# A change to a kernel

A Trainium2 kernel in raw Bass. Each change is traced through the code before it is run; then its result is given, and at the end why.

## The reference

~~~python
import numpy as np
import jax
import jax.numpy as jnp
def _softmax(x, axis=-1):
    return jax.nn.softmax(x, axis=axis)
def _gelu(x):
    return jax.nn.gelu(x, approximate=True)
def _silu(x):
    return jax.nn.silu(x)
def _sigmoid(x):
    return jax.nn.sigmoid(x)
def _layernorm(x, axis=-1, eps=1e-05):
    m = jnp.mean(x, axis=axis, keepdims=True)
    v = jnp.var(x, axis=axis, keepdims=True)
    return (x - m) / jnp.sqrt(v + eps)
def _scatter_add(tgt, idx, src, axis=0):
    return tgt.at[idx].add(src)
def _segment_sum(src, seg, n):
    return jax.ops.segment_sum(src, seg, n)
kernel_name = 'mk_macaron_d1_jaxref_r4_4d23a0'
def setup_inputs(seed: int=0):
    np.random.seed(seed)
    _w = jnp.asarray
    def _L0_attn_setup():
        import jax, jax.numpy as jnp
        import numpy as np
        EPS = 1e-08
        key = jax.random.key(seed)
        k0, k1, k2, k3 = jax.random.split(key, 4)
        B, S, D = (8, 512, 256)
        scale = 1.0 / np.sqrt(D)
        x = jax.random.normal(k0, (B, S, D), dtype=jnp.float32)
        Wq = jax.random.normal(k1, (D, D), dtype=jnp.float32) * scale
        Wk = jax.random.normal(k2, (D, D), dtype=jnp.float32) * scale
        Wv = jax.random.normal(k3, (D, D), dtype=jnp.float32) * scale
        return {'x': x, 'Wq': Wq, 'Wk': Wk, 'Wv': Wv}
    _L0_attn_in = _L0_attn_setup()
    def _L0_ffn_setup():
        import jax, jax.numpy as jnp
        import numpy as np
        D_MODEL = 256
        H_SHARED = 512
        H_ROUTED = 256
        N_EXPERTS = 8
        TOP_K = 2
        key = jax.random.key(seed)
        ks = jax.random.split(key, 8)
        B, T = (2, 512)
        sc_d = 1.0 / np.sqrt(D_MODEL)
        sc_hs = 1.0 / np.sqrt(H_SHARED)
        sc_hr = 1.0 / np.sqrt(H_ROUTED)
        return {'x': jax.random.normal(ks[0], (B, T, D_MODEL), dtype=jnp.float32), 'router_w': jax.random.normal(ks[1], (N_EXPERTS, D_MODEL), dtype=jnp.float32) * sc_d, 'router_bias': jnp.zeros((N_EXPERTS,), dtype=jnp.float32), 'sw1': jax.random.normal(ks[2], (D_MODEL, H_SHARED), dtype=jnp.float32) * sc_d, 'sw3': jax.random.normal(ks[3], (D_MODEL, H_SHARED), dtype=jnp.float32) * sc_d, 'sw2': jax.random.normal(ks[4], (H_SHARED, D_MODEL), dtype=jnp.float32) * sc_hs, 'ew1': jax.random.normal(ks[5], (N_EXPERTS, D_MODEL, H_ROUTED), dtype=jnp.float32) * sc_d, 'ew2': jax.random.normal(ks[6], (N_EXPERTS, H_ROUTED, D_MODEL), dtype=jnp.float32) * sc_hr}
    _L0_ffn_in = _L0_ffn_setup()
    _d = {'L0_attn_x': _L0_attn_in['x'], 'L0_attn_Wq': _L0_attn_in['Wq'], 'L0_attn_Wk': _L0_attn_in['Wk'], 'L0_attn_Wv': _L0_attn_in['Wv'], 'L0_ffn_router_w': _L0_ffn_in['router_w'], 'L0_ffn_router_bias': _L0_ffn_in['router_bias'], 'L0_ffn_sw1': _L0_ffn_in['sw1'], 'L0_ffn_sw3': _L0_ffn_in['sw3'], 'L0_ffn_sw2': _L0_ffn_in['sw2'], 'L0_ffn_ew1': _L0_ffn_in['ew1'], 'L0_ffn_ew2': _L0_ffn_in['ew2']}
    _x0 = _d['L0_attn_x']
    _d['L0_attn_x'] = jax.random.normal(jax.random.fold_in(jax.random.key(seed), 1), (8, 1024, 256), dtype=_x0.dtype)
    del _x0
    return _d
def reference(L0_attn_x, L0_attn_Wq, L0_attn_Wk, L0_attn_Wv, L0_ffn_router_w, L0_ffn_router_bias, L0_ffn_sw1, L0_ffn_sw3, L0_ffn_sw2, L0_ffn_ew1, L0_ffn_ew2):
    def _L0_attn_ref(x, Wq, Wk, Wv):
        import jax, jax.numpy as jnp
        import numpy as np
        EPS = 1e-08
        D = x.shape[-1]
        q = jnp.einsum('bsd,ed->bse', x, Wq)
        k = jnp.einsum('bsd,ed->bse', x, Wk)
        v = jnp.einsum('bsd,ed->bse', x, Wv)
        fk = jnp.fft.rfft(k, axis=-1)
        fk = fk / (jnp.abs(fk) + EPS)
        fq = jnp.fft.rfft(q, axis=-1)
        fq = fq / (jnp.abs(fq) + EPS)
        fv = jnp.fft.rfft(v, axis=-1)
        fkv = jnp.cumsum(fk * fv, axis=-2)
        values_hat = jnp.fft.irfft(fkv * jnp.conj(fq), n=D, axis=-1)
        return x + values_hat
    def _L0_ffn_ref(x, router_w, router_bias, sw1, sw3, sw2, ew1, ew2):
        import jax, jax.numpy as jnp
        import numpy as np
        D_MODEL = 256
        H_SHARED = 512
        H_ROUTED = 256
        N_EXPERTS = 8
        TOP_K = 2
        B, T, C = x.shape
        xf = x.reshape(-1, C)
        shared_out = jax.nn.silu(xf @ sw1) * (xf @ sw3) @ sw2
        s = jax.nn.sigmoid((xf @ router_w.T).astype(jnp.float32))
        sel_scores = s + router_bias.astype(jnp.float32)
        _, topk_idx = jax.lax.top_k(sel_scores, TOP_K)
        s_sel = jnp.take_along_axis(s, topk_idx, axis=1)
        denom = s_sel.sum(axis=1, keepdims=True)
        gates = jnp.where(denom > 1e-09, s_sel / (denom + 1e-09), 1.0 / TOP_K).astype(x.dtype)
        one_hot = jax.nn.one_hot(topk_idx, N_EXPERTS, dtype=x.dtype)
        comb = jnp.einsum('nke,nk->ne', one_hot, gates)
        h = jax.nn.gelu(jnp.einsum('nd,edh->neh', xf, ew1), approximate=False)
        y = jnp.einsum('neh,ehd->ned', h, ew2)
        routed_out = jnp.einsum('ned,ne->nd', y, comb)
        return (shared_out + routed_out).reshape(B, T, C)
    x = L0_attn_x
    x = x + 0.5 * _L0_ffn_ref(_layernorm(x, axis=-1), L0_ffn_router_w, L0_ffn_router_bias, L0_ffn_sw1, L0_ffn_sw3, L0_ffn_sw2, L0_ffn_ew1, L0_ffn_ew2)
    x = x + _L0_attn_ref(_layernorm(x, axis=-1), L0_attn_Wq, L0_attn_Wk, L0_attn_Wv)
    x = x + 0.5 * _L0_ffn_ref(_layernorm(x, axis=-1), L0_ffn_router_w, L0_ffn_router_bias, L0_ffn_sw1, L0_ffn_sw3, L0_ffn_sw2, L0_ffn_ew1, L0_ffn_ew2)
    return x
_drawn_inputs = setup_inputs
def setup_inputs(seed=0):
    import zlib
    import numpy as np
    out = dict(_drawn_inputs(seed))
    spreads = {'L0_ffn_router_bias': (0.0, 0.1)}
    factors = {}
    for name, (base, spread) in spreads.items():
        noise = np.random.default_rng([zlib.crc32(name.encode()), seed]).standard_normal(out[name].shape)
        drawn = base * np.exp(spread * noise) if base else spread * noise
        out[name] = jnp.asarray(drawn.astype(out[name].dtype))
    for name, factor in factors.items():
        out[name] = (out[name] * factor).astype(out[name].dtype)
    return out
~~~

## The kernel

This version passes the check below. Parts that the changes do not touch are left out, as marked.

~~~python
from contextlib import ExitStack
import numpy as np
import concourse.bass as bass
from concourse import mybir
F32 = mybir.dt.float32
F32R = mybir.dt.float32r
BF16 = mybir.dt.bfloat16
I32 = mybir.dt.int32
ALU = mybir.AluOpType
ACT = mybir.ActivationFunctionType
AX = mybir.AxisListType
P = 128
B, S, D = 8, 1024, 256
TOKENS = B * S
TILES = TOKENS // P
J = 4
CH = TILES // J
N = J * P
KD = D // P
FS = 512
M = FS // P
E, TOPK = 8, 2
HR = 256
CAP = TOKENS + P
ROW = D + 8
LISTS = TOPK * E
RB = TILES + E - 2
BLOCKS = TOPK * RB
PAIRS = BLOCKS // 2
HALF = PAIRS // 2
SPARE = E * P
RS = E * CAP + SPARE
TRASH = LISTS * P + TOPK * SPARE
TURNS = [(PAIRS - i + 3) // 4 for i in range(4)]
LN_EPS, FFT_EPS, GATE_EPS = 1e-5, 1e-8, 1e-9
NF = D // 2
NW = D + 2
DVE_A, DVE_T = 76, 43
C_ID, C_TRI, C_ONE, C_RESE, C_RESJ = 0, 128, 256, 384, 416
C_BASE, C_ONE8, C_THR, C_BLK, C_END = 480, 496, 504, 568, 568 + BLOCKS
def constants():
# ... lines 42 to 60 left out
    w[0] = 1.0 / D
    inv = np.concatenate([w * np.cos(ang.T), -w * np.sin(ang.T)]).astype(np.float32)
    tok = (p[:, None] + P * np.arange(TILES)[None, :]).astype(np.float32)
    fill = np.zeros((TRASH, ROW), np.float32)
    fill[:, D] = TOKENS + np.arange(TRASH)
    sign = ((1.0 - 2.0 * (np.arange(D) % 2)) / D).astype(np.float32).reshape(1, D)
    return {"c_main": c, "c_sign": sign, "c_fwd": fwd, "c_inv": inv, "c_tok": tok, "c_fill": fill}
class Tally:
    def __init__(self, eng, sem):
        self.eng, self.sem, self.n, self.reg = eng, sem, 0, 0
    def link(self, ins):
        self.n += 1
        ins.then_inc(self.sem, 1)
    def settle(self):
        self.eng.wait_ge(self.sem, self.reg + self.n)
def run_steps(eng, step, lo, a, b, hi, unroll, tally=None, per_turn=0):
    for s in range(lo, a):
        step(s, s % unroll, s // unroll)
    n0 = tally.n if tally else 0
    if b == a:
        for s in range(b, hi):
            step(s, s % unroll, s // unroll)
        return
    with eng.Fori(0, (b - a) // unroll) as i:
        if tally:
            tally.reg = i * per_turn
        for u in range(unroll):
            step(i * unroll + (a + u), (a + u) % unroll, i + a // unroll)
    if tally:
        assert tally.n - n0 == per_turn, (tally.n - n0, per_turn)
        tally.reg = 0
        tally.n = n0 + per_turn * ((b - a) // unroll)
    for s in range(b, hi):
        step(s, s % unroll, s // unroll)
def inside(c, n):
    return not isinstance(c, int) or 0 <= c < n
def atleast(eng, sem, value):
    if not isinstance(value, int) or value > 0:
        eng.wait_ge(sem, value)
def build(nc, x, wq, wk, wv, rw, rb, sw1, sw3, sw2, ew1, ew2, c_main, c_fwd, c_inv, c_tok, c_fill, c_sign, out):
    ctx = ExitStack()
    with ctx:
        def sb(name, shape, dt):
            return ctx.enter_context(nc.sbuf_tensor(name, shape, dt))
        def sem(name):
            return ctx.enter_context(nc.semaphore(name))
        lists = nc.dram_tensor("lists", (TOPK * RS, ROW), F32, kind="Internal").ap()
        sums = [nc.dram_tensor(f"sums{i}", (TOKENS + TRASH, D), F32, kind="Internal").ap() for i in range(2)]
        X = sb("X", [P, TILES, D], F32)
        EW = {(w, h): sb(f"ew{w}_{h}", [P, E * KD * HR], F32R) for w in (1, 2) for h in "hl"}
        cst = sb("cst", [P, C_END], F32)
        tok = sb("tok", [P, TILES], F32)
# ... lines 113 to 115 left out
        table = sb("table", [1, 2 * BLOCKS + LISTS], I32)
# ... lines 117 to 123 left out
        ident = cst[:, C_ID:C_ID + P]
# ... lines 125 to 130 left out
        def place(phase, name, shape, dt, at=None):
            size = int(np.prod(shape[1:])) * (2 if dt == BF16 else 4)
            if at is None:
                at = cursor.get(phase, 0)
                cursor[phase] = (at + size + 31) // 32 * 32
            where[name] = at
            assert at + size <= region_size, (phase, name, at + size, region_size)
            return nc.alloc_sbuf_tensor_at(f"{phase}_{name}", shape, dt, offset=region_at + at)
        where = {}
        SW = {(w, h): place("a", f"sw{w}{h}", [P, 2 * FS], F32R) for w in (1, 3, 2) for h in "hl"}
        RW = {h: place("a", f"rw{h}", [P, KD, E], F32R) for h in "hl"}
        rows = place("a", "rows", [P, 2, J, ROW], F32)
        XT = {h: place("a", f"xt{h}", [P, 2, KD, N], F32R) for h in "hl"}
        U = {h: place("a", f"u{h}", [P, M, N], F32R) for h in "hl"}
        gate_u = place("a", "gate_u", [P, 2, N], F32)
        prob = place("a", "prob", [P, J, E], F32)
        small = place("a", "small", [P, 15, J, E], F32)
        slots = place("a", "slots", [P, 2, 2, J], I32)
        inc_b = place("a", "inc_b", [P, 2, LISTS, J], BF16)
        raw_sw = {1: place("w", "raw_sw1", [P, 2 * FS], F32, where["rows"]),
# ... lines 151 to 156 left out
        XB = place("b", "xb", [P, 4, 2, ROW], F32)
        XBT = {h: place("b", f"xbt{h}", [P, 2, KD, 2, P], F32R) for h in "hl"}
        HB = place("b", "hb", [P, 2, 2, HR], F32)
        HT = {h: place("b", f"ht{h}", [P, 2, KD, 2, P], F32R) for h in "hl"}
        YB = place("b", "yb", [P, 4, 2, D], F32)
        goal = place("b", "goal", [P, 4, 2], I32)
        over = place("b", "over", [1, LISTS, TILES], F32)
        past = place("b", "past", [1, 2, BLOCKS, E], F32)
        line = place("b", "line", [1, 6, BLOCKS], F32)
        WF = {h: place("t", f"wf{h}", [P, KD, 3, NW], F32R) for h in "hl"}
        WI = {h: place("t", f"wi{h}", [P, 2, D], F32R) for h in "hl"}
        sign = place("t", "sign", [1, D], F32R)
        XN = place("t", "xn", [P, J, D], F32)
        XA = {h: place("t", f"xa{h}", [P, KD, N], F32R) for h in "hl"}
        FK = place("t", "fk", [P, 2, N], F32)
        PR = place("t", "pr", [P, 2, N], F32)
        FQ = place("t", "fq", [P, 2, N], F32)
        RN = place("t", "rn", [P, 2, N], F32)
        CUM = place("t", "cum", [P, 2, N], F32)
        ny = place("t", "ny", [P, 96], F32)
        PN = {h: place("t", f"pn{h}", [1, J, P], F32R) for h in "hl"}
        PQ = place("t", "pq", [P, 2, N], F32)
        PS = place("t", "ps", [P, 2, N], F32, where["rn"])
        KV = place("t", "kv", [P, 2, N], F32, where["fq"])
        VH = {h: place("t", f"vh{h}", [P, 2, N], F32R) for h in "hl"}
# ... lines 182 to 185 left out
        bank = ctx.enter_context(nc.psum_tensor("bank", [P, 8, 512], F32))
        def apart(eng):
            eng.sem_inc(s_passed, 1)
# ... lines 189 to 191 left out
        s_spare, s_mat, s_mps, s_mhi, s_mlo = sem("spare_rows"), sem("mat_in"), sem("mat_ps"), sem("mat_hi"), sem("mat_lo")
        s_x = [sem("x_in0"), sem("x_in1")]
        s_var, s_rstd = sem("var_ok"), sem("rstd_ok")
        s_xn, s_tps, s_xh, s_xl = sem("xn_ok"), sem("xt_ps"), sem("xt_h"), sem("xt_l")
        s_logit, s_prob, s_mask, s_rank, s_slot = (sem("logits"), sem("prob_ok"), sem("mask_ok"), sem("rank_ps"),
                                                   sem("slots_ok"))
        s_hps, s_sig, s_u, s_uh, s_ul = sem("h_ps"), sem("sig_ok"), sem("u_ok"), sem("u_hi"), sem("u_lo")
        s_ops, s_xout, s_scat, s_gated = sem("o_ps"), sem("x_out"), sem("scattered"), sem("gates_ok")
        s_table, s_tail = sem("table_ok"), sem("tail_rows")
        s_xb = [sem(f"xb_in{i}") for i in range(4)]
        s_bps, s_bh, s_bl, s_mm1, s_gelu = sem("xb_ps"), sem("xb_h"), sem("xb_l"), sem("h1_ps"), sem("gelu_ok")
        s_hT, s_hh, s_hl, s_yps, s_yok = sem("ht_ps"), sem("ht_h"), sem("ht_l"), sem("y_ps"), sem("y_ok")
        s_ysc = [sem(f"y_out{i}") for i in range(4)]
        s_txn, s_add, s_atp, s_ah, s_al = sem("a_xn"), sem("a_added"), sem("a_xt_ps"), sem("a_xt_h"), sem("a_xt_l")
# ... lines 206 to 209 left out
        s_nkv, s_nsum, s_npq, s_nt, s_nh, s_nl = (sem("nyq_kv"), sem("nyq_sum"), sem("nyq_pq"), sem("nyq_t"),
                                                  sem("nyq_h"), sem("nyq_l"))
        s_qinv, s_qn, s_ps, s_aps, s_aout = sem("q_inverse"), sem("q_norm"), sem("ps_ok"), sem("a_ps"), sem("a_out")
        s_base, s_store = sem("base_out"), sem("stored")
        s_dve, s_pool = sem("dve_chain"), sem("pool_chain")
        x_d = x.rearrange("b s d -> (b s) d").rearrange("(t p) d -> p t d", p=P)
        out_d = out.rearrange("b s d -> (b s) d").rearrange("(t p) d -> p t d", p=P)
        sums_d = [a[0:TOKENS, :].rearrange("(t p) d -> p t d", p=P) for a in sums]
        YW = [32 * n for n in TURNS]
        block = ctx.enter_context(nc.Block())
        @block.sync
        def _(sp):
            sp.dma_start(cst[:], c_main).then_inc(s_const, 16)
            sp.dma_start(tok[:], c_tok).then_inc(s_const, 16)
            def shared_weights():
                sp.dma_start(raw_rw[:], rw).then_inc(s_raw, 16)
# ... lines 226 to 233 left out
                sp.dma_start(raw_ew[i + 1][:].rearrange("p e k n -> p (e k) n"),
                             src.rearrange("e (k p) n -> p (e k) n", p=P)).then_inc(s_raw_e[i], 16)
            for r in range(TOPK):
                sp.dma_start(lists[r * RS + E * CAP:(r + 1) * RS, :],
                             c_fill[LISTS * P + r * SPARE:LISTS * P + (r + 1) * SPARE, :]).then_inc(s_spare, 16)
            for i in range(2):
                sp.dma_start(sums[i][TOKENS:TOKENS + TRASH, :], c_fill[:, 0:D]).then_inc(s_spare, 16)
            def load_x(c, par, half):
                atleast(sp, s_x[par], half * 16)
                sp.dma_start(X[:, bass.ds(c * J, J), :], x_d[:, bass.ds(c * J, J), :]).then_inc(s_x[par], 16)
            run_steps(sp, load_x, 0, 2, CH, CH, 2)
            def store_base(layer):
                def step(c, par, half):
                    sp.wait_ge(s_xout, c * 2 + (2 * CH * layer + 2))
                    sp.dma_start(sums_d[layer][:, bass.ds(c * J, J), :],
                                 X[:, bass.ds(c * J, J), :]).then_inc(s_base, 16)
                run_steps(sp, step, 0, 2, CH, CH, 2)
            def phase_b(layer):
                sp.wait_ge(s_table, layer + 1)
                for i in range(LISTS):
                    end = sp.value_load(table[0:1, 2 * BLOCKS + i:2 * BLOCKS + i + 1], min_val=0,
                                        max_val=(TOPK - 1) * RS + (E - 1) * CAP + TOKENS)
                    sp.dma_start(lists[bass.ds(end, P), :], c_fill[i * P:(i + 1) * P, :]).then_inc(s_tail, 16)
                sp.wait_ge(s_tail, LISTS * 16 * (layer + 1))
                sp.wait_ge(s_spare, 64)
                sp.wait_ge(s_scat, 2 * J * 16 * CH * (layer + 1))
                p0 = PAIRS * layer
                def step(n, slot, q):
                    atleast(sp, s_yok, n + (p0 - 3) if not isinstance(n, int) or n >= 4 else 0)
                    for blk in range(2):
                        row = sp.value_load(table[0:1, bass.ds(n * 2 + blk, 1)], min_val=0, max_val=TOPK * RS - P)
                        sp.dma_start(XB[:, slot, blk, :], lists[bass.ds(row, P), :]).then_inc(s_xb[slot], 16)
                run_steps(sp, step, 0, 4, PAIRS - 2, PAIRS, 4)
            def results_in(layer):
                for i in range(4):
                    sp.wait_ge(s_ysc[i], YW[i] * (layer + 1))
            store_base(0)
            phase_b(0)
            results_in(0)
            def load_sums(c, par, half):
                sp.wait_ge(s_x[par], half * 16 + 16 * CH // 2)
                sp.dma_start(X[:, bass.ds(c * J, J), :], sums_d[0][:, bass.ds(c * J, J), :]).then_inc(s_x[par], 16)
            run_steps(sp, load_sums, 0, 2, 2, 2, 2)
            for i, src in enumerate((wk, wv, wq)):
                sp.dma_start(raw_w[i][:], src.rearrange("(k p) n -> p k n", p=P)).then_inc(s_mat, 16)
# ... lines 279 to 281 left out
            run_steps(sp, load_sums, 2, 2, CH, CH, 2)
            sp.wait_ge(s_aout, 2 * CH)
            shared_weights()
            store_base(1)
            phase_b(1)
            results_in(1)
            for i in range(8):
                sp.dma_start(out_d[:, i * 8:(i + 1) * 8, :], sums_d[1][:, i * 8:(i + 1) * 8, :]).then_inc(s_store, 16)
            sp.wait_ge(s_store, 16 * 8)
        @block.gpsimd
        def _(pool):
            ch = Tally(pool, s_pool)
# ... lines 294 to 302 left out
            def phase_a(layer):
                g0, v0 = CH * layer, 2 * CH * layer
                def step(s, par, half):
                    if inside(s + 3, CH):
                        rstd_of(1 - par, s + (v0 + 4))
                    if inside(s + 1, CH):
                        c, g, q = s + 1, s + (g0 + 1), 1 - par
                        atleast(pool, s_scat, g * 128)
                        pool.wait_ge(s_xn, g + 1)
                        ch.link(pool.tensor_copy(rows[:, q, :, D:D + 1], tok[:, bass.ds(c * J, J)].unsqueeze(2)))
                        pool.wait_ge(s_gated, g + 1)
                        pool.wait_ge(s_slot, g + 1)
                        ch.settle()
                        apart(pool)
                        for k in range(TOPK):
                            for j in range(J):
                                pool.indirect_dma_start(
                                    out=lists, out_offset=bass.IndirectOffsetOnAxis(ap=slots[:, q, k, j:j + 1], axis=0),
                                    in_=rows[:, q, j, :], in_offset=None).then_inc(s_scat, 16)
                run_steps(pool, step, -3, 2, CH - 4, CH, 2, ch, 8)
            def phase_b(layer):
                def step(n, slot, q):
                    pool.wait_ge(s_yok, n + (PAIRS * layer + 1))
                    apart(pool)
                    for blk in range(2):
                        pool.indirect_dma_start(
                            out=sums[layer],
                            out_offset=bass.IndirectOffsetOnAxis(ap=goal[:, slot, blk:blk + 1], axis=0),
                            in_=YB[:, slot, blk, :], in_offset=None, compute_op=ALU.add).then_inc(s_ysc[slot], 16)
                pool.wait_ge(s_base, 16 * CH * (layer + 1))
                run_steps(pool, step, 0, 0, HALF - 3, HALF, 4)
                for i in range(4):
                    pool.wait_ge(s_ysc[i], YW[i] * layer + 32 * ((HALF - i + 3) // 4))
                run_steps(pool, step, HALF, HALF + 1, PAIRS - 2, PAIRS, 4)
            pool.wait_ge(s_small, 1)
            phase_a(0)
            phase_b(0)
            def attention(s, par, half):
                now, nxt = inside(s, CH), inside(s + 1, CH)
                if now:
# ... lines 343 to 362 left out
        def _(act):
            def copy(o, i):
                return act.activation(o, i, ACT.Copy)
            def shared_weights(layer):
                act.wait_ge(s_raw, 128 * (layer + 1))
                for w in (1, 3, 2):
                    copy(SW[w, "h"][:], raw_sw[w][:]).then_inc(s_whi, 1)
                act.wait_ge(s_rps, 2 * layer + 1)
                copy(RW["h"][:], bank[:, 7, 0:KD * E].rearrange("p (k e) -> p k e", k=KD)).then_inc(s_whi, 1)
            def phase_a(layer):
                g0, v0 = CH * layer, 2 * CH * layer
                def sigmoid_gate(s, m):
                    n = s * M + (g0 * M + m)
                    act.wait_ge(s_hps, n + 1)
                    atleast(act, s_ul, n - 1)
                    act.activation(gate_u[:, m % 2, :], bank[:, 2 + 2 * (m % 2), :], ACT.Sigmoid).then_inc(s_sig, 1)
# ... lines 379 to 384 left out
                def step(s, par, half):
# ... lines 386 to 389 left out
                        sigmoid_gate(s, 2)
                        high_u(s, 2)
                    if nxt:
                        act.wait_ge(s_logit, s + (g0 + 2))
                        atleast(act, s_gated, s + (g0 + 1))
                        act.activation(prob[:].rearrange("p j e -> p (j e)"), bank[:, 7, 0:J * E],
                                       ACT.Sigmoid).then_inc(s_prob, 1)
                    if now:
                        sigmoid_gate(s, 3)
                    if far:
                        act.wait_ge(s_rstd, s + (v0 + 3))
                        atleast(act, s_scat, s * 128 + 128 * (g0 + 1) if now else 128 * g0)
# ... lines 402 to 423 left out
            def phase_b(layer):
                p0 = PAIRS * layer
                def step(s, u, q):
                    par = u % 2
                    if inside(s - 1, PAIRS):
                        act.wait_ge(s_hT, s + p0)
                        copy(HT["h"][:, 1 - par].rearrange("p k b t -> p (k b t)"),
                             bank[:, 4 + 1 - par, :]).then_inc(s_hh, 1)
                    if inside(s + 1, PAIRS):
                        act.wait_ge(s_bps, s + (p0 + 2))
                        copy(XBT["h"][:, 1 - par].rearrange("p k b t -> p (k b t)"),
                             bank[:, 1 - par, :]).then_inc(s_bh, 1)
                    if inside(s, PAIRS):
                        act.wait_ge(s_mm1, s + (p0 + 1))
                        act.activation(HB[:, par].rearrange("p b n -> p (b n)"), bank[:, 2 + par, :],
                                       ACT.Gelu).then_inc(s_gelu, 1)
                run_steps(act, step, -1, 4, PAIRS - 6, PAIRS + 1, 4)
            def attention(s, par, half):
                now, nxt = inside(s, CH), inside(s + 1, CH)
                if now:
# ... lines 444 to 493 left out
        def _(pe):
            def three(o, a, b, first, last):
                pe.matmul(o, a("h"), b("h"), start=first, stop=False)
                pe.matmul(o, a("h"), b("l"), start=False, stop=False)
                return pe.matmul(o, a("l"), b("h"), start=False, stop=last)
# ... lines 499 to 507 left out
            def phase_a(layer):
# ... lines 509 to 518 left out
                def router(c, par):
                    g = c + g0
                    pe.wait_ge(s_xl, g + 1)
                    atleast(pe, s_slot, g)
                    for j in range(J):
                        for k in range(KD):
                            ins = three(bank[:, 7, j * E:(j + 1) * E], lambda h: XT[h][:, par, k, j * P:(j + 1) * P],
                                        lambda h: RW[h][:, k, :], k == 0, k == KD - 1)
                    ins.then_inc(s_logit, 1)
                def ranks(c, par):
                    g = c + g0
                    pe.wait_ge(s_mask, g + 1)
                    pe.matmul(bank[:, 7, 64:64 + J * LISTS], tri_b[:], inc_b[:, 0].rearrange("p e j -> p (e j)"),
                              start=True, stop=False)
                    pe.matmul(bank[:, 7, 64:64 + J * LISTS], ones_b[:], inc_b[:, 1].rearrange("p e j -> p (e j)"),
                              start=False, stop=True)
                    pe.matmul(bank[:, 7, 128:128 + LISTS], ones_b[:], inc_b[:, 1, :, J - 1], start=True,
                              stop=True).then_inc(s_rank, 1)
                def hidden(c, par, m):
                    n = c * M + (g0 * M + m)
                    atleast(pe, s_u, n - 1)
                    for w, o in ((1, 2 + 2 * (m % 2)), (3, 3 + 2 * (m % 2))):
                        for k in range(KD):
                            ins = three(bank[:, o, :], lambda h: SW[w, h][:, k * FS + m * P:k * FS + (m + 1) * P],
                                        lambda h: XT[h][:, par, k, :], k == 0, k == KD - 1)
                    ins.then_inc(s_hps, 1)
                def down(c, par, half):
                    g = c + g0
                    if half == 0:
                        pe.wait_ge(s_ul, g * M + M)
                        atleast(pe, s_xout, g * 2)
                    elif inside(c + 2, CH):
                        pe.wait_ge(s_xl, g + 3)
                    for i in range(2):
# ... lines 553 to 558 left out
                def step(s, par, half):
                    now, nxt, far = inside(s, CH), inside(s + 1, CH), inside(s + 2, CH)
                    if now:
                        hidden(s, par, 2)
                    if nxt:
                        router(s + 1, 1 - par)
                    if now:
                        hidden(s, par, 3)
                    if nxt:
                        hidden(s + 1, 1 - par, 0)
                        ranks(s + 1, 1 - par)
                        hidden(s + 1, 1 - par, 1)
                    if far:
                        transposes(s + 2, par)
                    if now:
                        down(s, par, 0)
                        down(s, par, 1)
# ... lines 576 to 707 left out
        def _(dve):
            ch = Tally(dve, s_dve)
            def low(o, v, h):
                return dve.tensor_tensor(o, v, h.bitcast(F32), ALU.subtract)
# ... lines 712 to 730 left out
            def phase_a(layer):
# ... lines 732 to 796 left out
                def places(c, par):
# ... lines 798 to 807 left out
                    ch.settle()
                    ch.link(dve.tensor_reduce(few[:, 8:8 + 2 * J].rearrange("p (k j) -> p k j", k=2), prod2, AX.X, ALU.add))
                    ch.settle()
                    dve.tensor_copy(slots[:, par], few[:, 8:8 + 2 * J].rearrange("p (k j) -> p k j",
                                                                                 k=2)).then_inc(s_slot, 1)
                def hidden(s, m):
                    n = s * M + (g0 * M + m)
                    gu = gate_u[:, m % 2, :]
                    dve.wait_ge(s_sig, n + 1)
                    ch.link(dve.tensor_tensor(gu, gu, bank[:, 2 + 2 * (m % 2), :], ALU.mult))
                    ch.settle()
                    dve.tensor_tensor(gu, gu, bank[:, 3 + 2 * (m % 2), :], ALU.mult).then_inc(s_u, 1)
                def low_u(s, m):
                    n = s * M + (g0 * M + m)
                    dve.wait_ge(s_uh, n + 1)
                    low(U["l"][:, m, :], gate_u[:, m % 2, :], U["h"][:, m, :]).then_inc(s_ul, 1)
                def step(s, par, half):
# ... lines 825 to 831 left out
                    if inside(s + 3, CH):
                        if layer == 0:
                            dve.wait_ge(s_x[1 - par], half * 16 + 32 + 16 * par)
                            apart(dve)
                        stats(s + 3, 1 - par)
                    if now:
                        low_u(s, 0)
                        low_u(s, 1)
                        hidden(s, 2)
                        low_u(s, 2)
                    if nxt:
                        route(s + 1)
                    if now:
                        hidden(s, 3)
                        low_u(s, 3)
                    if nxt:
                        hidden(s + 1, 0)
# ... lines 849 to 861 left out
            def block_table(layer):
# ... lines 863 to 896 left out
                dve.scalar_tensor_tensor(table[:, 0:BLOCKS], line[:, 3], float(CAP), line[:, 5],
                                         ALU.mult, ALU.add).then_inc(s_table, 1)
            def phase_b(layer):
                p0 = PAIRS * layer
                def step(s, u, q, r):
                    par = u % 2
                    flat = "p k b t -> p (k b t)"
                    if inside(s - 1, PAIRS):
                        dve.wait_ge(s_hh, s + p0)
                        low(HT["l"][:, 1 - par].rearrange(flat), bank[:, 5 - par, :],
                            HT["h"][:, 1 - par].rearrange(flat)).then_inc(s_hl, 1)
                    if inside(s + 1, PAIRS):
                        slot = (u + 1) % 4
                        turn = q if u < 3 else q + 1
                        atleast(dve, s_ysc[slot], turn * 32 + YW[slot] * layer)
                        dve.wait_ge(s_bh, s + (p0 + 2))
                        dve.tensor_copy(goal[:, slot, :], XB[:, slot, :, D])
                        low(XBT["l"][:, 1 - par].rearrange(flat), bank[:, 1 - par, :],
                            XBT["h"][:, 1 - par].rearrange(flat)).then_inc(s_bl, 1)
                    if inside(s - 1, PAIRS):
                        slot = (u + 3) % 4
                        dve.wait_ge(s_yps, s + p0)
                        for blk in range(2):
                            ins = dve.tensor_scalar(YB[:, slot, blk, :], bank[:, 7 - par, blk * D:(blk + 1) * D],
                                                    XB[:, slot, blk, D + 1 + r:D + 2 + r], None, ALU.mult)
                        ins.then_inc(s_yok, 1)
                run_steps(dve, lambda s, u, q: step(s, u, q, 0), -1, 4, HALF - 3, HALF + 1, 4)
                run_steps(dve, lambda s, u, q: step(s, u, q, 1), HALF + 1, HALF + 1, PAIRS - 6, PAIRS + 1, 4)
            def attention(s, par, half):
                now, nxt = inside(s, CH), inside(s + 1, CH)
                if nxt:
                    c = s + 1
                    dve.wait_ge(s_x[1 - par], half * 16 + 16 + 16 * CH // 2 + 16 * par)
                    apart(dve)
                    stats(c, 1 - par)
# ... lines 932 to 1035 left out
_INS = ["L0_attn_x", "L0_attn_Wq", "L0_attn_Wk", "L0_attn_Wv", "L0_ffn_router_w", "L0_ffn_router_bias", "L0_ffn_sw1",
        "L0_ffn_sw3", "L0_ffn_sw2", "L0_ffn_ew1", "L0_ffn_ew2"]
def kernel(**inputs):
# ... lines 1039 to 1043 left out
    args = {n: nc.dram_tensor(n, a.shape, mybir.dt.from_np(a.dtype), kind="ExternalInput").ap() for n, a in data.items()}
    out = nc.dram_tensor("out_0", (B, S, D), F32, kind="ExternalOutput").ap()
# ... lines 1046 to 1049 left out
~~~

## The check

Each version is built for the chip and then run in the instruction-level simulator with its race detector on. The run must end, and the outputs must be finite and agree with the reference within bounds. A version can fail by a data race, a semaphore race, a deadlock, NaN or inf, wrong values, a read of memory that it has not written, or a refusal by the build. The simulator fills memory that was never written with NaN and refuses most reads of bytes that still belong to an earlier tile.

## Change 1, to the kernel above

~~~diff
--- before.py
+++ after.py
@@ -28,14 +28,15 @@
 BLOCKS = TOPK * RB
 PAIRS = BLOCKS // 2
 HALF = PAIRS // 2
+LAG = 2
 SPARE = E * P
 RS = E * CAP + SPARE
-TRASH = LISTS * P + TOPK * SPARE
+NOWHERE = float(1 << 20)
 TURNS = [(PAIRS - i + 3) // 4 for i in range(4)]
 LN_EPS, FFT_EPS, GATE_EPS = 1e-5, 1e-8, 1e-9
 NF = D // 2
 NW = D + 2
-DVE_A, DVE_T = 76, 43
+DVE_A, DVE_T = 78, 43
 C_ID, C_TRI, C_ONE, C_RESE, C_RESJ = 0, 128, 256, 384, 416
 C_BASE, C_ONE8, C_THR, C_BLK, C_END = 480, 496, 504, 568, 568 + BLOCKS
 def constants():
@@ -61,8 +62,8 @@
     w[0] = 1.0 / D
     inv = np.concatenate([w * np.cos(ang.T), -w * np.sin(ang.T)]).astype(np.float32)
     tok = (p[:, None] + P * np.arange(TILES)[None, :]).astype(np.float32)
-    fill = np.zeros((TRASH, ROW), np.float32)
-    fill[:, D] = TOKENS + np.arange(TRASH)
+    fill = np.zeros((SPARE, ROW), np.float32)
+    fill[:, D] = fill[:, D + 3] = NOWHERE
     sign = ((1.0 - 2.0 * (np.arange(D) % 2)) / D).astype(np.float32).reshape(1, D)
     return {"c_main": c, "c_sign": sign, "c_fwd": fwd, "c_inv": inv, "c_tok": tok, "c_fill": fill}
 class Tally:
@@ -105,7 +106,8 @@
         def sem(name):
             return ctx.enter_context(nc.semaphore(name))
         lists = nc.dram_tensor("lists", (TOPK * RS, ROW), F32, kind="Internal").ap()
-        sums = [nc.dram_tensor(f"sums{i}", (TOKENS + TRASH, D), F32, kind="Internal").ap() for i in range(2)]
+        base = nc.dram_tensor("base", (TOPK * RS, D), F32, kind="Internal").ap()
+        sums = nc.dram_tensor("sums", (TOKENS, D), F32, kind="Internal").ap()
         X = sb("X", [P, TILES, D], F32)
         EW = {(w, h): sb(f"ew{w}_{h}", [P, E * KD * HR], F32R) for w in (1, 2) for h in "hl"}
         cst = sb("cst", [P, C_END], F32)
@@ -144,6 +146,7 @@
         U = {h: place("a", f"u{h}", [P, M, N], F32R) for h in "hl"}
         gate_u = place("a", "gate_u", [P, 2, N], F32)
         prob = place("a", "prob", [P, J, E], F32)
+        sig_t = place("a", "sig_t", [E, N], F32)
         small = place("a", "small", [P, 15, J, E], F32)
         slots = place("a", "slots", [P, 2, 2, J], I32)
         inc_b = place("a", "inc_b", [P, 2, LISTS, J], BF16)
@@ -159,6 +162,7 @@
         HB = place("b", "hb", [P, 2, 2, HR], F32)
         HT = {h: place("b", f"ht{h}", [P, 2, KD, 2, P], F32R) for h in "hl"}
         YB = place("b", "yb", [P, 4, 2, D], F32)
+        BB = place("b", "bb", [P, 4, 2, D], F32)
         goal = place("b", "goal", [P, 4, 2], I32)
         over = place("b", "over", [1, LISTS, TILES], F32)
         past = place("b", "past", [1, 2, BLOCKS, E], F32)
@@ -193,12 +197,14 @@
         s_x = [sem("x_in0"), sem("x_in1")]
         s_var, s_rstd = sem("var_ok"), sem("rstd_ok")
         s_xn, s_tps, s_xh, s_xl = sem("xn_ok"), sem("xt_ps"), sem("xt_h"), sem("xt_l")
+        s_rt, s_rsig = sem("router_ps"), sem("router_sig")
         s_logit, s_prob, s_mask, s_rank, s_slot = (sem("logits"), sem("prob_ok"), sem("mask_ok"), sem("rank_ps"),
                                                    sem("slots_ok"))
         s_hps, s_sig, s_u, s_uh, s_ul = sem("h_ps"), sem("sig_ok"), sem("u_ok"), sem("u_hi"), sem("u_lo")
         s_ops, s_xout, s_scat, s_gated = sem("o_ps"), sem("x_out"), sem("scattered"), sem("gates_ok")
-        s_table, s_tail = sem("table_ok"), sem("tail_rows")
+        s_table, s_tail, s_base_tail = sem("table_ok"), sem("tail_rows"), sem("base_tail_rows")
         s_xb = [sem(f"xb_in{i}") for i in range(4)]
+        s_bb = [sem(f"base_in{i}") for i in range(4)]
         s_bps, s_bh, s_bl, s_mm1, s_gelu = sem("xb_ps"), sem("xb_h"), sem("xb_l"), sem("h1_ps"), sem("gelu_ok")
         s_hT, s_hh, s_hl, s_yps, s_yok = sem("ht_ps"), sem("ht_h"), sem("ht_l"), sem("y_ps"), sem("y_ok")
         s_ysc = [sem(f"y_out{i}") for i in range(4)]
@@ -210,11 +216,11 @@
         s_nkv, s_nsum, s_npq, s_nt, s_nh, s_nl = (sem("nyq_kv"), sem("nyq_sum"), sem("nyq_pq"), sem("nyq_t"),
                                                   sem("nyq_h"), sem("nyq_l"))
         s_qinv, s_qn, s_ps, s_aps, s_aout = sem("q_inverse"), sem("q_norm"), sem("ps_ok"), sem("a_ps"), sem("a_out")
-        s_base, s_store = sem("base_out"), sem("stored")
+        s_base = sem("base_out")
         s_dve, s_pool = sem("dve_chain"), sem("pool_chain")
         x_d = x.rearrange("b s d -> (b s) d").rearrange("(t p) d -> p t d", p=P)
-        out_d = out.rearrange("b s d -> (b s) d").rearrange("(t p) d -> p t d", p=P)
-        sums_d = [a[0:TOKENS, :].rearrange("(t p) d -> p t d", p=P) for a in sums]
+        final = [sums, out.rearrange("b s d -> (b s) d")]
+        sums_d = sums.rearrange("(t p) d -> p t d", p=P)
         YW = [32 * n for n in TURNS]
         block = ctx.enter_context(nc.Block())
         @block.sync
@@ -234,45 +240,50 @@
                 sp.dma_start(raw_ew[i + 1][:].rearrange("p e k n -> p (e k) n"),
                              src.rearrange("e (k p) n -> p (e k) n", p=P)).then_inc(s_raw_e[i], 16)
             for r in range(TOPK):
-                sp.dma_start(lists[r * RS + E * CAP:(r + 1) * RS, :],
-                             c_fill[LISTS * P + r * SPARE:LISTS * P + (r + 1) * SPARE, :]).then_inc(s_spare, 16)
-            for i in range(2):
-                sp.dma_start(sums[i][TOKENS:TOKENS + TRASH, :], c_fill[:, 0:D]).then_inc(s_spare, 16)
+                sp.dma_start(lists[r * RS + E * CAP:(r + 1) * RS, :], c_fill).then_inc(s_spare, 16)
+                sp.dma_start(base[r * RS + E * CAP:(r + 1) * RS, :], c_fill[:, 0:D]).then_inc(s_spare, 16)
             def load_x(c, par, half):
                 atleast(sp, s_x[par], half * 16)
                 sp.dma_start(X[:, bass.ds(c * J, J), :], x_d[:, bass.ds(c * J, J), :]).then_inc(s_x[par], 16)
             run_steps(sp, load_x, 0, 2, CH, CH, 2)
-            def store_base(layer):
-                def step(c, par, half):
-                    sp.wait_ge(s_xout, c * 2 + (2 * CH * layer + 2))
-                    sp.dma_start(sums_d[layer][:, bass.ds(c * J, J), :],
-                                 X[:, bass.ds(c * J, J), :]).then_inc(s_base, 16)
-                run_steps(sp, step, 0, 2, CH, CH, 2)
             def phase_b(layer):
                 sp.wait_ge(s_table, layer + 1)
                 for i in range(LISTS):
                     end = sp.value_load(table[0:1, 2 * BLOCKS + i:2 * BLOCKS + i + 1], min_val=0,
                                         max_val=(TOPK - 1) * RS + (E - 1) * CAP + TOKENS)
-                    sp.dma_start(lists[bass.ds(end, P), :], c_fill[i * P:(i + 1) * P, :]).then_inc(s_tail, 16)
+                    sp.dma_start(lists[bass.ds(end, P), :], c_fill[0:P, :]).then_inc(s_tail, 16)
                 sp.wait_ge(s_tail, LISTS * 16 * (layer + 1))
                 sp.wait_ge(s_spare, 64)
                 sp.wait_ge(s_scat, 2 * J * 16 * CH * (layer + 1))
+                sp.wait_ge(s_base, J * 16 * CH * (layer + 1))
                 p0 = PAIRS * layer
+                def rows_of(n, blk):
+                    row = sp.value_load(table[0:1, bass.ds(n * 2 + blk, 1)], min_val=0, max_val=TOPK * RS - P)
+                    return bass.ds(row, P)
                 def step(n, slot, q):
-                    atleast(sp, s_yok, n + (p0 - 3) if not isinstance(n, int) or n >= 4 else 0)
-                    for blk in range(2):
-                        row = sp.value_load(table[0:1, bass.ds(n * 2 + blk, 1)], min_val=0, max_val=TOPK * RS - P)
-                        sp.dma_start(XB[:, slot, blk, :], lists[bass.ds(row, P), :]).then_inc(s_xb[slot], 16)
-                run_steps(sp, step, 0, 4, PAIRS - 2, PAIRS, 4)
+                    if inside(n, PAIRS):
+                        atleast(sp, s_yok, n + (p0 - 3) if not isinstance(n, int) or n >= 4 else 0)
+                        for blk in range(2):
+                            sp.dma_start(XB[:, slot, blk, :], lists[rows_of(n, blk), :]).then_inc(s_xb[slot], 16)
+                    if inside(n - LAG, PAIRS):
+                        if isinstance(n, int) and n == LAG:
+                            sp.wait_ge(s_base_tail, LISTS * 16 * (layer + 1))
+                        if isinstance(n, int) and n == HALF + LAG:
+                            for i in range(4):
+                                sp.wait_ge(s_ysc[i], YW[i] * layer + 32 * ((HALF - i + 3) // 4))
+                        back = (slot - LAG) % 4
+                        for blk in range(2):
+                            sp.dma_start(BB[:, back, blk, :], base[rows_of(n - LAG, blk), :]).then_inc(s_bb[back], 16)
+                run_steps(sp, step, 0, 4, HALF - 3, HALF + LAG + 3, 4)
+                run_steps(sp, step, HALF + LAG + 3, HALF + LAG + 3, PAIRS - 2, PAIRS + LAG, 4)
             def results_in(layer):
                 for i in range(4):
                     sp.wait_ge(s_ysc[i], YW[i] * (layer + 1))
-            store_base(0)
             phase_b(0)
             results_in(0)
             def load_sums(c, par, half):
                 sp.wait_ge(s_x[par], half * 16 + 16 * CH // 2)
-                sp.dma_start(X[:, bass.ds(c * J, J), :], sums_d[0][:, bass.ds(c * J, J), :]).then_inc(s_x[par], 16)
+                sp.dma_start(X[:, bass.ds(c * J, J), :], sums_d[:, bass.ds(c * J, J), :]).then_inc(s_x[par], 16)
             run_steps(sp, load_sums, 0, 2, 2, 2, 2)
             for i, src in enumerate((wk, wv, wq)):
                 sp.dma_start(raw_w[i][:], src.rearrange("(k p) n -> p k n", p=P)).then_inc(s_mat, 16)
@@ -282,12 +293,8 @@
             run_steps(sp, load_sums, 2, 2, CH, CH, 2)
             sp.wait_ge(s_aout, 2 * CH)
             shared_weights()
-            store_base(1)
             phase_b(1)
             results_in(1)
-            for i in range(8):
-                sp.dma_start(out_d[:, i * 8:(i + 1) * 8, :], sums_d[1][:, i * 8:(i + 1) * 8, :]).then_inc(s_store, 16)
-            sp.wait_ge(s_store, 16 * 8)
         @block.gpsimd
         def _(pool):
             ch = Tally(pool, s_pool)
@@ -305,11 +312,19 @@
                 def step(s, par, half):
                     if inside(s + 3, CH):
                         rstd_of(1 - par, s + (v0 + 4))
+                    if inside(s - 1, CH):
+                        pool.wait_ge(s_xout, s * 2 + 2 * g0)
+                        apart(pool)
+                        for j in range(J):
+                            pool.indirect_dma_start(
+                                out=base, out_offset=bass.IndirectOffsetOnAxis(ap=slots[:, 1 - par, 0, j:j + 1], axis=0),
+                                in_=X[:, (s - 1) * J + j, :],
+                                in_offset=None).then_inc(s_base, 16)
                     if inside(s + 1, CH):
                         c, g, q = s + 1, s + (g0 + 1), 1 - par
                         atleast(pool, s_scat, g * 128)
                         pool.wait_ge(s_xn, g + 1)
-                        ch.link(pool.tensor_copy(rows[:, q, :, D:D + 1], tok[:, bass.ds(c * J, J)].unsqueeze(2)))
+                        ch.link(pool.tensor_copy(rows[:, q, :, D + 3:D + 4], tok[:, bass.ds(c * J, J)].unsqueeze(2)))
                         pool.wait_ge(s_gated, g + 1)
                         pool.wait_ge(s_slot, g + 1)
                         ch.settle()
@@ -319,21 +334,18 @@
                                 pool.indirect_dma_start(
                                     out=lists, out_offset=bass.IndirectOffsetOnAxis(ap=slots[:, q, k, j:j + 1], axis=0),
                                     in_=rows[:, q, j, :], in_offset=None).then_inc(s_scat, 16)
-                run_steps(pool, step, -3, 2, CH - 4, CH, 2, ch, 8)
+                run_steps(pool, step, -3, CH + 1, CH + 1, CH + 1, 2)
             def phase_b(layer):
-                def step(n, slot, q):
+                def step(n, slot, to, limit):
                     pool.wait_ge(s_yok, n + (PAIRS * layer + 1))
                     apart(pool)
                     for blk in range(2):
                         pool.indirect_dma_start(
-                            out=sums[layer],
-                            out_offset=bass.IndirectOffsetOnAxis(ap=goal[:, slot, blk:blk + 1], axis=0),
-                            in_=YB[:, slot, blk, :], in_offset=None, compute_op=ALU.add).then_inc(s_ysc[slot], 16)
-                pool.wait_ge(s_base, 16 * CH * (layer + 1))
-                run_steps(pool, step, 0, 0, HALF - 3, HALF, 4)
-                for i in range(4):
-                    pool.wait_ge(s_ysc[i], YW[i] * layer + 32 * ((HALF - i + 3) // 4))
-                run_steps(pool, step, HALF, HALF + 1, PAIRS - 2, PAIRS, 4)
+                            out=to, out_offset=bass.IndirectOffsetOnAxis(ap=goal[:, slot, blk:blk + 1], axis=0),
+                            in_=YB[:, slot, blk, :], in_offset=None, bounds_check=limit - 1,
+                            oob_is_err=False).then_inc(s_ysc[slot], 16)
+                run_steps(pool, lambda n, u, q: step(n, u, base, TOPK * RS), 0, 0, HALF - 3, HALF, 4)
+                run_steps(pool, lambda n, u, q: step(n, u, final[layer], TOKENS), HALF, HALF + 1, PAIRS - 2, PAIRS, 4)
             pool.wait_ge(s_small, 1)
             phase_a(0)
             phase_b(0)
@@ -390,12 +402,15 @@
                         sigmoid_gate(s, 2)
                         high_u(s, 2)
                     if nxt:
+                        act.wait_ge(s_rt, s + (g0 + 2))
+                        atleast(act, s_logit, s + (g0 + 1))
+                        act.activation(sig_t[:], bank[0:E, 6, :], ACT.Sigmoid).then_inc(s_rsig, 1)
+                    if now:
+                        sigmoid_gate(s, 3)
+                    if nxt:
                         act.wait_ge(s_logit, s + (g0 + 2))
                         atleast(act, s_gated, s + (g0 + 1))
-                        act.activation(prob[:].rearrange("p j e -> p (j e)"), bank[:, 7, 0:J * E],
-                                       ACT.Sigmoid).then_inc(s_prob, 1)
-                    if now:
-                        sigmoid_gate(s, 3)
+                        copy(prob[:].rearrange("p j e -> p (j e)"), bank[:, 7, 0:J * E]).then_inc(s_prob, 1)
                     if far:
                         act.wait_ge(s_rstd, s + (v0 + 3))
                         atleast(act, s_scat, s * 128 + 128 * (g0 + 1) if now else 128 * g0)
@@ -437,6 +452,11 @@
                         act.wait_ge(s_mm1, s + (p0 + 1))
                         act.activation(HB[:, par].rearrange("p b n -> p (b n)"), bank[:, 2 + par, :],
                                        ACT.Gelu).then_inc(s_gelu, 1)
+                act.wait_ge(s_table, layer + 1)
+                for i in range(LISTS):
+                    end = act.value_load(table[0:1, 2 * BLOCKS + i:2 * BLOCKS + i + 1], min_val=0,
+                                         max_val=(TOPK - 1) * RS + (E - 1) * CAP + TOKENS)
+                    act.dma_start(base[bass.ds(end, P), :], c_fill[0:P, 0:D]).then_inc(s_base_tail, 16)
                 run_steps(act, step, -1, 4, PAIRS - 6, PAIRS + 1, 4)
             def attention(s, par, half):
                 now, nxt = inside(s, CH), inside(s + 1, CH)
@@ -519,11 +539,18 @@
                 def router(c, par):
                     g = c + g0
                     pe.wait_ge(s_xl, g + 1)
+                    atleast(pe, s_xout, g * 2 - 3)
+                    for k in range(KD):
+                        ins = three(bank[0:E, 6, :], lambda h: RW[h][:, k, :], lambda h: XT[h][:, par, k, :],
+                                    k == 0, k == KD - 1)
+                    ins.then_inc(s_rt, 1)
+                def probabilities(c, par):
+                    g = c + g0
+                    pe.wait_ge(s_rsig, g + 1)
                     atleast(pe, s_slot, g)
+                    apart(pe)
                     for j in range(J):
-                        for k in range(KD):
-                            ins = three(bank[:, 7, j * E:(j + 1) * E], lambda h: XT[h][:, par, k, j * P:(j + 1) * P],
-                                        lambda h: RW[h][:, k, :], k == 0, k == KD - 1)
+                        ins = pe.transpose(bank[:, 7, j * E:(j + 1) * E], sig_t[:, j * P:(j + 1) * P], ident[0:E, 0:E])
                     ins.then_inc(s_logit, 1)
                 def ranks(c, par):
                     g = c + g0
@@ -546,6 +573,8 @@
                     g = c + g0
                     if half == 0:
                         pe.wait_ge(s_ul, g * M + M)
+                        if inside(c + 1, CH):
+                            pe.wait_ge(s_rsig, g + 2)
                         atleast(pe, s_xout, g * 2)
                     elif inside(c + 2, CH):
                         pe.wait_ge(s_xl, g + 3)
@@ -565,9 +594,10 @@
                     if now:
                         hidden(s, par, 3)
                     if nxt:
+                        probabilities(s + 1, 1 - par)
                         hidden(s + 1, 1 - par, 0)
+                        hidden(s + 1, 1 - par, 1)
                         ranks(s + 1, 1 - par)
-                        hidden(s + 1, 1 - par, 1)
                     if far:
                         transposes(s + 2, par)
                     if now:
@@ -808,6 +838,8 @@
                     ch.settle()
                     ch.link(dve.tensor_reduce(few[:, 8:8 + 2 * J].rearrange("p (k j) -> p k j", k=2), prod2, AX.X, ALU.add))
                     ch.settle()
+                    ch.link(dve.tensor_copy(rows[:, par, :, D], few[:, 8 + J:8 + 2 * J]))
+                    atleast(dve, s_base, (g - 1) * 64)
                     dve.tensor_copy(slots[:, par], few[:, 8:8 + 2 * J].rearrange("p (k j) -> p k j",
                                                                                  k=2)).then_inc(s_slot, 1)
                 def hidden(s, m):
@@ -839,10 +871,10 @@
                         low_u(s, 1)
                         hidden(s, 2)
                         low_u(s, 2)
+                        hidden(s, 3)
                     if nxt:
                         route(s + 1)
                     if now:
-                        hidden(s, 3)
                         low_u(s, 3)
                     if nxt:
                         hidden(s + 1, 0)
@@ -898,7 +930,7 @@
                                          ALU.mult, ALU.add).then_inc(s_table, 1)
             def phase_b(layer):
                 p0 = PAIRS * layer
-                def step(s, u, q, r):
+                def step(s, u, q, r_in, r):
                     par = u % 2
                     flat = "p k b t -> p (k b t)"
                     if inside(s - 1, PAIRS):
@@ -910,18 +942,21 @@
                         turn = q if u < 3 else q + 1
                         atleast(dve, s_ysc[slot], turn * 32 + YW[slot] * layer)
                         dve.wait_ge(s_bh, s + (p0 + 2))
-                        dve.tensor_copy(goal[:, slot, :], XB[:, slot, :, D])
+                        dve.tensor_copy(goal[:, slot, :], XB[:, slot, :, D + 3 * r_in])
                         low(XBT["l"][:, 1 - par].rearrange(flat), bank[:, 1 - par, :],
                             XBT["h"][:, 1 - par].rearrange(flat)).then_inc(s_bl, 1)
                     if inside(s - 1, PAIRS):
                         slot = (u + 3) % 4
+                        dve.wait_ge(s_bb[slot], (q if u else q - 1) * 32 + (YW[slot] * layer + 32))
                         dve.wait_ge(s_yps, s + p0)
                         for blk in range(2):
-                            ins = dve.tensor_scalar(YB[:, slot, blk, :], bank[:, 7 - par, blk * D:(blk + 1) * D],
-                                                    XB[:, slot, blk, D + 1 + r:D + 2 + r], None, ALU.mult)
+                            ins = dve.scalar_tensor_tensor(YB[:, slot, blk, :], bank[:, 7 - par, blk * D:(blk + 1) * D],
+                                                           XB[:, slot, blk, D + 1 + r:D + 2 + r], BB[:, slot, blk, :],
+                                                           ALU.mult, ALU.add)
                         ins.then_inc(s_yok, 1)
-                run_steps(dve, lambda s, u, q: step(s, u, q, 0), -1, 4, HALF - 3, HALF + 1, 4)
-                run_steps(dve, lambda s, u, q: step(s, u, q, 1), HALF + 1, HALF + 1, PAIRS - 6, PAIRS + 1, 4)
+                run_steps(dve, lambda s, u, q: step(s, u, q, 0, 0), -1, 4, HALF - 3, HALF - 1, 4)
+                run_steps(dve, lambda s, u, q: step(s, u, q, 1, 0), HALF - 1, HALF + 1, HALF + 1, HALF + 1, 4)
+                run_steps(dve, lambda s, u, q: step(s, u, q, 1, 1), HALF + 1, HALF + 1, PAIRS - 6, PAIRS + 1, 4)
             def attention(s, par, half):
                 now, nxt = inside(s, CH), inside(s + 1, CH)
                 if nxt:
~~~

### Trace

1. The hunks in order.
- Constants: `LAG = 2`, `NOWHERE = 2^20`, `TRASH` gone, `DVE_A` 76 to 78. `fill` becomes [1024, 264], with columns D and D+3 set to NOWHERE.
- DRAM: one `base` (135168 rows) and one `sums` (8192 rows).
- SBUF: `sig_t` [8, 512] in region a, `BB` [P, 4, 2, 256] in region b.
- Semaphores: `s_rt`, `s_rsig`, `s_base_tail` and `s_bb` come; `s_store` goes.
- SP: spare fills, no `store_base`, BB loads two steps behind XB, no final copy.
- Pool: base scatter per chunk, column D+3, phase_a unrolled, plain bounded scatters in phase_b.
- ACT: sigmoid of bank 6, copy of bank 7, 16 tail DMAs.
- PE: router into bank 6, transposes into bank 7, `ranks` later.
- DVE: column D of rows, `s_base` wait, `hidden(s, 3)` earlier, `r_in`, scaled add with BB.

2. Sizes. CH=16, RB=70, BLOCKS=140, PAIRS=70, HALF=35, RS=8·8320+1024=67584. Region a sums to 24576+128+8448+16384+16384+4096+128+2048+1920+64+256 = 74432 bytes. Region b with BB ends near 61760, below it. The printed fixed tensors are 65536+65536+2832+256+1184, plus 512 if `tri_b` and `ones_b` are [P, 128] BF16: 135856. The sum is 210288 against about 212,800 usable, so about 2,500 remain for the left-out tensors. `region_size` is in left-out lines; the total cannot be formed and stays a risk for H.

3. Does the DVE tally agree? `places` gains one `ch.link`, and a turn holds two chunks: 76+2=78. `hidden` moves inside the same step. The Pool loop has a=b=hi=17, so range(-3, 17) runs with integers and the tally counts plainly; `X[:, (s - 1) * J + j, :]` has integer indices.

4. Base scatter. Chunk s-1 waits `s_xout` at 2s+2g0, exactly its two halves, and uses `slots[:, 1 - par, 0]`, its parity. The last trip, s=16, sends chunk 15. Each chunk adds 64, total 1024, which SP awaits as `J * 16 * CH`.

5. Can `slots` be overwritten early, or `(g - 1) * 64` be met by mixed increments? Chunk g overwrites chunk g-2's slots, and chunks 0..g-2 give (g-1)·64. Chunk g-1's base scatter comes in Pool step g, after Pool waited `s_slot` g+1 in step g-1. So it cannot be in flight during the DVE wait, and the value is exact. Nor is there a cycle: Pool step s issues base(s-1) before waiting for slot(s+1), and xout(s-1) comes in DVE step s, before that step's `places`.

6. Column D is written by DVE just before the `slots` copy that increments `s_slot`. DVE is strict FIFO by the Trainium skill's "TensorE: Matmul & The Clock Gate", and Pool awaits `s_slot` before its DMA. Chunk g-2's list scatter had finished, since ACT awaited `s_scat` before writing that chunk's rows, and routing follows from them. Who fills columns D+4 to D+7 is in left-out lines.

7. Router in bank 6. router(g) waits `s_xout` 2g-3, the first half of chunk g-2, the last down issued in steady state. That half 0 uses bank 6 is left out, though the count fits. At s=0, router(1) follows router(0) with no down between; `probabilities(0)` waited `s_rsig` 1, so ACT's read is over. Down of chunk c waits `s_rsig` g+2, the sigmoid of c+1. After attention, `s_xl` 17 needs ACT and DVE to have passed it.

8. Shapes: stationary RW [128, 8], moving XT [128, 512], output [8, 512] on partitions 0-7, one bank. Transpose of `sig_t` [8, 128] with an 8×8 identity gives [128, 8] fp32, and fp32 into PSUM is legal. `sig_t` is rewritten only after `s_logit` s+g0+1, the prior chunk's transposes. Bank 7 is free at `s_slot` g; `ranks` waits `s_mask`, which follows the prob copy, so PE and ACT do not meet in bank 7.

9. Does moving `ranks` behind hidden(s+1, 1) make a cycle? That hidden needs `s_u` 4s+4, from DVE hidden(s, 3). That needs ACT sigmoid_gate(s, 3), behind `s_rt`, given by router(s+1), which PE issues before hidden(s, 3). DVE now does hidden(s, 3) before `route`, so the chain closes without `ranks`. ACT's prob copy needs probabilities(s+1), which needs `s_rsig` and the previous chunk's `s_slot`. Had DVE kept its old order it would have hung; it did not.

10. Phase b dataflow. Round 0 reads base at first-choice rows (x plus shared part), adds gate·y and writes base at the second slot from column D. Round 1 reads there and writes the token row from column D+3. Goals: s+1 ≤ 34 takes D (runs up to s=33), s=34 and 35 take D+3 with gate 0, s ≥ 36 takes D+3 with gate 1. Pairs 33 and 34 are the y blocks at s=34 and 35, so gate 0 is right.

11. Padding. List tails carry NOWHERE and zero gates; base tails and spares are zero, so BB has no NaN. 2^20 exceeds 135167 and 8191, so `oob_is_err=False` skips those rows. Spare fills are four DMAs, 64. Each token is written once, so no accumulate is needed.

12. SP loops: 0-3, seven turns to 31, integers 32-39, seven turns 40-67, then 68-71. n=2 and n=37 are both integers, so both special waits are emitted. At n=37 the half wait is 9, 9, 9, 8 turns of 32, total 35 pairs. Can DVE finish pair 34 before it? BB(34) went at n=36, XB(36) too, and goal(36) needs `s_ysc[0]` 288, pairs 0 to 32. Yes. Pair 35 needs BB(35), issued after this wait, so no later increment can fill the counts.

13. `s_bb`: s=1 awaits 32 on slot 0, s=4 awaits 32 on slot 3, s=5 awaits 64 on slot 0; layer 1 adds YW. BB(n-2) replaces BB(n-6), and `s_yok` n-3 covers pair n-4. At n=70 and 71 the earlier wait at n=69 (66, pair 65) covers pairs 64 and 65.

14. BB overlays XT of region a. SP passes `s_table`, which DVE raises after its last x_out, hence after PE's last hidden. ACT's tail DMAs also follow `s_table`, and SP awaits 256 of `s_base_tail` per layer before BB(0). Tail rows lie past every real row, within CAP, so round 0 scatters do not touch them.

15. The new DVE operation takes one PSUM tensor, one SBUF tensor and a [P, 1] scalar, all starting at partition 0: legal. `load_sums` follows `results_in(0)`; the end waits `results_in(1)`, covering writes to `out`.

16. No printed line gives a fault. The riskiest new access is the round 1 read of base rows scattered in round 0, closed by the `s_ysc` waits at `n == HALF + LAG`. Remaining doubt lies in the region size and the left-out overlays. The forecast is a pass.

Verdict before the run: it passes the check (chance of passing: 80 in 100).

### Result

The version passed the check. It also gave the right result on a Trainium2 chip.

## Why change 1 passed

A near version produced NaN or inf:

~~~text
NonfiniteError: base has 31488 nan elements, 96.09375%
~~~

From that version to this one (the hunks that bear on the fault; 2 others are left out):

~~~diff
--- before.py
+++ after.py
@@ -203,5 +203,5 @@
         s_hps, s_sig, s_u, s_uh, s_ul = sem("h_ps"), sem("sig_ok"), sem("u_ok"), sem("u_hi"), sem("u_lo")
         s_ops, s_xout, s_scat, s_gated = sem("o_ps"), sem("x_out"), sem("scattered"), sem("gates_ok")
-        s_table, s_tail = sem("table_ok"), sem("tail_rows")
+        s_table, s_tail, s_base_tail = sem("table_ok"), sem("tail_rows"), sem("base_tail_rows")
         s_xb = [sem(f"xb_in{i}") for i in range(4)]
         s_bb = [sem(f"base_in{i}") for i in range(4)]
@@ -242,4 +242,5 @@
             for r in range(TOPK):
                 sp.dma_start(lists[r * RS + E * CAP:(r + 1) * RS, :], c_fill).then_inc(s_spare, 16)
+                sp.dma_start(base[r * RS + E * CAP:(r + 1) * RS, :], c_fill[:, 0:D]).then_inc(s_spare, 16)
             def load_x(c, par, half):
                 atleast(sp, s_x[par], half * 16)
@@ -253,5 +254,5 @@
                     sp.dma_start(lists[bass.ds(end, P), :], c_fill[0:P, :]).then_inc(s_tail, 16)
                 sp.wait_ge(s_tail, LISTS * 16 * (layer + 1))
-                sp.wait_ge(s_spare, 32)
+                sp.wait_ge(s_spare, 64)
                 sp.wait_ge(s_scat, 2 * J * 16 * CH * (layer + 1))
                 sp.wait_ge(s_base, J * 16 * CH * (layer + 1))
@@ -266,4 +267,6 @@
                             sp.dma_start(XB[:, slot, blk, :], lists[rows_of(n, blk), :]).then_inc(s_xb[slot], 16)
                     if inside(n - LAG, PAIRS):
+                        if isinstance(n, int) and n == LAG:
+                            sp.wait_ge(s_base_tail, LISTS * 16 * (layer + 1))
                         if isinstance(n, int) and n == HALF + LAG:
                             for i in range(4):
@@ -450,4 +453,9 @@
                         act.activation(HB[:, par].rearrange("p b n -> p (b n)"), bank[:, 2 + par, :],
                                        ACT.Gelu).then_inc(s_gelu, 1)
+                act.wait_ge(s_table, layer + 1)
+                for i in range(LISTS):
+                    end = act.value_load(table[0:1, 2 * BLOCKS + i:2 * BLOCKS + i + 1], min_val=0,
+                                         max_val=(TOPK - 1) * RS + (E - 1) * CAP + TOKENS)
+                    act.dma_start(base[bass.ds(end, P), :], c_fill[0:P, 0:D]).then_inc(s_base_tail, 16)
                 run_steps(act, step, -1, 4, PAIRS - 6, PAIRS + 1, 4)
             def attention(s, par, half):
~~~

The place most easily broken is the new read `BB[:, back, blk, :], base[rows_of(n - LAG, blk), :]`. It fetches 128 rows, but a list's last block holds fewer real tokens. The rows past its end are written only by `act.dma_start(base[bass.ds(end, P), :], c_fill[0:P, 0:D])`, and SP holds back pair 0's read with `sp.wait_ge(s_base_tail, LISTS * 16 * (layer + 1))`, that is 256 in the first layer. The spare rows come from `c_fill[:, 0:D]` under `sp.wait_ge(s_spare, 64)`.

The near version has none of these. Its message, "base has 31488 nan elements, 96.09375%", fits one 128 by 256 block: 32768 elements, of which 31488 are 123 whole rows. Five rows had been scattered and 123 never written. That points to a partly filled list block. A block wholly in the spare rows would be 100% NaN. The instruction is not named, but the BB load is the only line that reads `base`.

The deciding rule is the check's: memory never written holds NaN. Padding rows are dropped on the way out by their `NOWHERE` goal, but that does not make the read of `base` legal. A near version with only the spare fills or only the tail fills was not run.

The trace in hindsight. The forecast was right. Steps 11 and 14 decided it: zeroed base tails and spares, and 256 on `s_base_tail` before the first BB load. Step 16 ranked the round 1 read as riskiest; the near run shows that the unwritten tail rows were the closer danger, though both have closing lines. The pass settles step 2's doubt about `region_size`, whose recounted 210288 bytes stand. Step 6 rested on left-out lines for who writes columns D+4 to D+7 and the rows, step 7 on `down` using bank 6 in half 0, and step 16 on the overlays. Step 9's statement that the old DVE order would hang is not supported: it holds only if `route` waits for `s_rank`, and that body is left out. The printed waits alone give no such cycle, since `probabilities(s + 1, 1 - par)` and the prob copy do not need DVE's `hidden(s, 3)`. The old order was not run.

To carry over. When a change adds a fixed-size block read of a scratch DRAM tensor filled by scatters, check that the partial tail of every list and the spare blocks are written, and that the reader waits for those fills, even if the results of those rows are discarded.
